# Ordering of the v_cur snapshot in the token loop, and the PE-to-DVE handshake on psO in the expert loop

A Trainium2 kernel in raw Bass, reviewed for correctness before it was run.

## The reference

~~~python
import numpy as np
import jax
import jax.numpy as jnp
def _softmax(x, axis=-1):
    return jax.nn.softmax(x, axis=axis)
def _gelu(x):
    return jax.nn.gelu(x, approximate=True)
def _silu(x):
    return jax.nn.silu(x)
def _sigmoid(x):
    return jax.nn.sigmoid(x)
def _layernorm(x, axis=-1, eps=1e-05):
    m = jnp.mean(x, axis=axis, keepdims=True)
    v = jnp.var(x, axis=axis, keepdims=True)
    return (x - m) / jnp.sqrt(v + eps)
def _scatter_add(tgt, idx, src, axis=0):
    return tgt.at[idx].add(src)
def _segment_sum(src, seg, n):
    return jax.ops.segment_sum(src, seg, n)
kernel_name = 'mk_audio_tower_d1_tok_audfeat512_r4_4d97aa'
def setup_inputs(seed: int=0):
    np.random.seed(seed)
    _w = jnp.asarray
    def _rec_inputs():
        import jax
        import jax.numpy as jnp
        _rk = jax.random.key(seed)
        x = -0.00190633 + 1.00279 * jax.random.normal(jax.random.fold_in(_rk, 1), (16, 750, 7), jnp.float32)
        return x
    x = _rec_inputs()
    def _L0_tok_setup():
        import jax, jax.numpy as jnp
        import numpy as np
        SIG_DEPTH = 4
        def _outer(a, b):
            return (a[:, :, None] * b[:, None, :]).reshape(a.shape[0], -1)
        key = jax.random.key(seed)
        k1, k2 = jax.random.split(key)
        B, L, Cin = (64, 64, 7)
        out_dim = 128
        C = Cin + 1
        sig_channels = sum((C ** k for k in range(1, SIG_DEPTH + 1)))
        inp = jax.random.normal(k1, (B, L, Cin), dtype=jnp.float32)
        W = jax.random.normal(k2, (out_dim, sig_channels), dtype=jnp.float32) * 0.02
        b = jnp.zeros((out_dim,), dtype=jnp.float32)
        return {'inp': inp, 'W': W, 'b': b}
    _L0_tok_all = _L0_tok_setup()
    _L0_tok_in = {k: v for k, v in _L0_tok_all.items() if k in ('W', 'b')}
    del _L0_tok_all
    def _L0_attn_setup():
        import jax, jax.numpy as jnp
        import numpy as np
        B, N_CTX, D_MODEL = (2, 1024, 128)
        key = jax.random.key(seed)
        kx, kw = jax.random.split(key)
        x = jax.random.normal(kx, (B, N_CTX, D_MODEL), dtype=jnp.float32)
        W = jax.random.normal(kw, (D_MODEL, D_MODEL), dtype=jnp.float32) * 0.02
        return {'x': x, 'W': W}
    _L0_attn_all = _L0_attn_setup()
    _L0_attn_in = {k: v for k, v in _L0_attn_all.items() if k in ('W',)}
    del _L0_attn_all
    def _L0_ffn_setup():
        import jax, jax.numpy as jnp
        import numpy as np
        from jax import lax
        N_EXPERTS = 16
        TOP_K = 2
        D_MODEL = 128
        D_FF = 512
        key = jax.random.key(seed)
        ks = jax.random.split(key, 7)
        s_in = 1.0 / np.sqrt(D_MODEL)
        s_ff = 1.0 / np.sqrt(D_FF)
        x = jax.random.normal(ks[0], (2, 512, D_MODEL), dtype=jnp.float32)
        router_w = jax.random.uniform(ks[1], (N_EXPERTS, D_MODEL), jnp.float32, -s_in, s_in)
        router_b = jax.random.uniform(ks[2], (N_EXPERTS,), jnp.float32, -s_in, s_in)
        w1 = jax.random.uniform(ks[3], (N_EXPERTS, D_FF, D_MODEL), jnp.float32, -s_in, s_in)
        b1 = jax.random.uniform(ks[4], (N_EXPERTS, D_FF), jnp.float32, -s_in, s_in)
        w2 = jax.random.uniform(ks[5], (N_EXPERTS, D_MODEL, D_FF), jnp.float32, -s_ff, s_ff)
        b2 = jax.random.uniform(ks[6], (N_EXPERTS, D_MODEL), jnp.float32, -s_ff, s_ff)
        return {'x': x, 'router_w': router_w, 'router_b': router_b, 'w1': w1, 'b1': b1, 'w2': w2, 'b2': b2}
    _L0_ffn_all = _L0_ffn_setup()
    _L0_ffn_in = {k: v for k, v in _L0_ffn_all.items() if k in ('router_w', 'router_b', 'w1', 'b1', 'w2', 'b2')}
    del _L0_ffn_all
    return {'x': x, 'L0_tok_W': _L0_tok_in['W'], 'L0_tok_b': _L0_tok_in['b'], 'L0_attn_W': _L0_attn_in['W'], 'L0_ffn_router_w': _L0_ffn_in['router_w'], 'L0_ffn_router_b': _L0_ffn_in['router_b'], 'L0_ffn_w1': _L0_ffn_in['w1'], 'L0_ffn_b1': _L0_ffn_in['b1'], 'L0_ffn_w2': _L0_ffn_in['w2'], 'L0_ffn_b2': _L0_ffn_in['b2']}
def reference(x, L0_tok_W, L0_tok_b, L0_attn_W, L0_ffn_router_w, L0_ffn_router_b, L0_ffn_w1, L0_ffn_b1, L0_ffn_w2, L0_ffn_b2):
    import jax
    import jax.numpy as jnp
    def _L0_tok_ref(inp, W, b):
        import jax, jax.numpy as jnp
        import numpy as np
        SIG_DEPTH = 4
        def _outer(a, b):
            return (a[:, :, None] * b[:, None, :]).reshape(a.shape[0], -1)
        B, L, Cin = inp.shape
        t = jnp.broadcast_to(jnp.linspace(0.0, 1.0, L, dtype=inp.dtype)[None, :, None], (B, L, 1))
        x = jnp.concatenate([t, inp], axis=-1)
        C = Cin + 1
        d = SIG_DEPTH
        dx = jnp.transpose(x[:, 1:] - x[:, :-1], (1, 0, 2))
        init = tuple((jnp.zeros((B, C ** (k + 1)), x.dtype) for k in range(d)))
        def step(levels, v):
            e = [v]
            for k in range(1, d):
                e.append(_outer(e[-1], v) / (k + 1))
            new = []
            for k in range(d):
                acc = levels[k] + e[k]
                for i in range(k):
                    acc = acc + _outer(levels[i], e[k - 1 - i])
                new.append(acc)
            sig = jnp.concatenate(new, axis=-1)
            return (tuple(new), sig)
        _, sigs = jax.lax.scan(step, init, dx)
        sigs = jnp.transpose(sigs, (1, 0, 2))
        return sigs @ W.T + b
    def _L0_attn_ref(x, W):
        import jax, jax.numpy as jnp
        import numpy as np
        B, N_CTX, D_MODEL = (2, 1024, 128)
        n_ctx = x.shape[-2]
        K = jnp.einsum('bnd,ed->bne', x, W)
        causal = jnp.tril(jnp.ones((n_ctx, n_ctx), dtype=bool))
        mask = jnp.where(causal, 0.0, -jnp.inf).astype(x.dtype)
        scores = jnp.einsum('bqd,bkd->bqk', x, K) + mask
        attn = jax.nn.softmax(scores, axis=-1)
        return x + jnp.einsum('bqk,bkd->bqd', attn, K)
    def _L0_ffn_ref(x, router_w, router_b, w1, b1, w2, b2):
        import jax, jax.numpy as jnp
        import numpy as np
        from jax import lax
        N_EXPERTS = 16
        TOP_K = 2
        D_MODEL = 128
        D_FF = 512
        B, S, D = x.shape
        xt = x.reshape(-1, D)
        logits = xt @ router_w.T + router_b
        probs = jax.nn.softmax(logits, axis=-1)
        topk_p, topk_i = lax.top_k(probs, TOP_K)
        onehot = jax.nn.one_hot(topk_i, N_EXPERTS, dtype=probs.dtype)
        gates = jnp.sum(onehot * topk_p[..., None], axis=1)
        def expert_step(acc, packed):
            w1e, b1e, w2e, b2e, ge = packed
            h = jax.nn.gelu(xt @ w1e.T + b1e, approximate=False)
            y = h @ w2e.T + b2e
            return (acc + y * ge[:, None], None)
        out, _ = lax.scan(expert_step, jnp.zeros_like(xt), (w1, b1, w2, b2, gates.T))
        return out.reshape(B, S, D)
    h = _L0_tok_ref(x, L0_tok_W, L0_tok_b)
    h = h + _L0_attn_ref(_layernorm(h, axis=-1), L0_attn_W)
    h = h + _L0_ffn_ref(_layernorm(h, axis=-1), L0_ffn_router_w, L0_ffn_router_b, L0_ffn_w1, L0_ffn_b1, L0_ffn_w2, L0_ffn_b2)
    return h
_drawn_inputs = setup_inputs
def setup_inputs(seed=0):
    import zlib
    import numpy as np
    out = dict(_drawn_inputs(seed))
    spreads = {'L0_tok_b': (0.0, 2.0)}
    factors = {'L0_attn_W': 28.224,
     'L0_ffn_router_w': 8.0,
     'L0_ffn_router_b': 28.837,
     'L0_ffn_w1': 8.0,
     'L0_ffn_b1': 60.585,
     'L0_ffn_w2': 8.0,
     'L0_ffn_b2': 200.0}
    for name, (base, spread) in spreads.items():
        noise = np.random.default_rng([zlib.crc32(name.encode()), seed]).standard_normal(out[name].shape)
        drawn = base * np.exp(spread * noise) if base else spread * noise
        out[name] = jnp.asarray(drawn.astype(out[name].dtype))
    for name, factor in factors.items():
        out[name] = (out[name] * factor).astype(out[name].dtype)
    return out
~~~

## The kernel before

This version failed with a data race:

~~~text
RaceCondition: Single-core race (core 0)
WRITE(v_cur) without proper synchronization with prior op READ(v_cur) which is DVE instruction #132, but this WRITE is only synchronized with DVE instructions through #131.
Prior Instruction I-1063 : DVE TensorScalarPtr wait:S[ch_w]>=36 out=[dt.float32@dy_set+128:[[256, 128], [1, 128]]] in=[dt.float32@psP_set+896:[[1024, 128], [1, 128]], dt.float32@v_cur_set+47:[[48, 128], [1, 1]], dt.float32@dy_set+128:[[256, 128], [1, 128]]] op0=AluOpType.mult reverse0=False op1=AluOpType.add reverse1=False apply_transpose=False is_tensor_scalar_addr=False is_scalar_tensor_tensor=True is_tensor_tensor_scan=False negate_second_output=False  update:S[weighted]++1
Current Instruction I-1073 : DVE TensorCopy wait:S[loc3_ready]>=8 out=[dt.float32@v_cur_set:[[48, 128], [1, 48]]] in=[dt.float32@v_nxt_set:[[48, 128], [1, 48]]]  update:S[v_cur_ready]++1
~~~

Parts that the change does not touch are left out, as marked.

~~~python
from contextlib import ExitStack
import concourse.bass as bass
from concourse import mybir
F32 = mybir.dt.float32
F32R = mybir.dt.float32r
BF16 = mybir.dt.bfloat16
U32 = mybir.dt.uint32
ALU = mybir.AluOpType
ACT = mybir.ActivationFunctionType
AX = mybir.AxisListType
P = 128
B = 16
STEPS = 749
T = 6
LAST = STEPS - (T - 1) * P
C = 8
D = 128
E = 16
FF = 512
LH = 4
EPS = 1e-5
MASKED = -1e30
MAGIC = float(0x5F3759DF)
GROUPS = [[0, 1, 2], [3], [4], [5]]
PLACE = {0: 0, 2: P, 1: 4 * P, 3: 0, 4: 0, 5: 0}
def after(eng, sem, value):
    if not isinstance(value, int) or value > 0:
        eng.wait_ge(sem, value)
# ... lines 29 to 37 left out
def build(nc, xa, xb, x0, w4, w3x, w3y, tok_b, attn_w, router_w, router_b, w1, b1, w2, b2, out):
    ctx = ExitStack()
    with ctx:
        def sb(name, shape, dt=F32):
            return ctx.enter_context(nc.sbuf_tensor(name, shape, dt))
        def sem(name):
            return ctx.enter_context(nc.semaphore(name))
        BT = B * T
# ... lines 46 to 106 left out
        x2T_all = nc.dram_tensor("x2T_all", [P, BT * P], F32).ap()
# ... lines 108 to 116 left out
        psP = ctx.enter_context(nc.psum_tensor("psP", [P, 2, 512], F32))
        psA = ctx.enter_context(nc.psum_tensor("psA", [P, 2, 512], F32))
        psS = ctx.enter_context(nc.psum_tensor("psS", [P, 512], F32))
        psO = ctx.enter_context(nc.psum_tensor("psO", [P, 512], F32))
        psW = ctx.enter_context(nc.psum_tensor("psW", [P, 1024], F32))
# ... lines 122 to 132 left out
        pack_sum, pack_copied = sem("pack_sum"), sem("pack_copied")
        main_done, weighted = sem("main_done"), sem("weighted")
        rundy_ready, path_sum, h_ready = sem("rundy_ready"), sem("path_sum"), sem("h_ready")
        ch_pre, ch_w, ch_run2, ch_setup = sem("ch_pre"), sem("ch_w"), sem("ch_run2"), sem("ch_setup")
# ... lines 137 to 144 left out
        h_stored, x2T_stored = sem("h_stored"), sem("x2T_stored")
        wl, up, gelu, down, acc = sem("w_loaded"), sem("up"), sem("gelu_done"), sem("down"), sem("acc")
        ups = sem("ups")
        NH = BT * P // 1024
# ... lines 149 to 152 left out
        N_LN = 7 + 12
        N_PRE = 2
        N_FIN = 17
        N_PC = 7
        N_CONST = 15
# ... lines 158 to 198 left out
        def _(pool):
# ... lines 200 to 231 left out
            def run2_of(b):
                pool.wait_ge(inc2_ready, b + 1)
                after(pool, s2_sum, b)
                link = Link(pool, ch_run2, b * (T - 2), T - 2)
                for i in range(T - 1):
# ... lines 237 to 241 left out
            def loc3_of(b, i, v):
                pool.wait_ge(a2_ready, b + 1)
                after(pool, a3_sum, 2 * T * b + 2 * i - 2)
                g.tensor_tensor(loc3[:, i % 2, :].rearrange("p (a c) -> p a c", c=C),
                                c2[:, i, :].unsqueeze(2).broadcast_to([P, 64, C]),
                                v[:, i, :].unsqueeze(1).broadcast_to([P, 64, C]),
                                ALU.mult).then_inc(loc3_ready, 1)
            def rundy_of(b, i):
                pool.wait_ge(weighted, 2 * T * b + 2 * i + 2)
                after(pool, path_sum, b * T + i)
                if i >= 1:
                    pool.wait_ge(rundy_ready, (T - 1) * b + i)
# ... lines 254 to 256 left out
            def save_h(a):
                pool.wait_ge(h_ready, T * a + T)
                after(pool, x2_ready, a)
                after(pool, h_stored, a * 16)
                g.tensor_tensor(h1[:], hb[:], carry[:, 0, 0:1].unsqueeze(2).broadcast_to([P, T, D]), ALU.add).then_inc(h_saved, 1)
            def body(b, tok, att):
# ... lines 263 to 284 left out
        def _(act):
# ... lines 286 to 290 left out
            def hi_of(b, i):
                for h in range(2):
                    act.wait_ge(a3_sum, 2 * T * b + 2 * i + h + 1)
                    if h == 0:
                        after(act, main_done, 2 * T * b + 2 * i - 2)
                        if i == 0:
                            pass
# ... lines 298 to 307 left out
            def h_of(b, i):
                act.wait_ge(path_sum, T * b + i + 1)
                if i == 0:
                    after(act, h_saved, b)
                    after(act, x1_ready, b)
                a_.activation(hb[:, i, :], psS[:, 0:P], ACT.Copy).then_inc(h_ready, 1)
            def x1T_copy(a):
# ... lines 315 to 331 left out
            def x2T_copy(f):
                act.wait_ge(x2T_psum, f + 1)
                after(act, x2T_stored, 16 * f)
                a_.activation(x2T[:], psW[:, 0:T * P], ACT.Copy).then_inc(x2T_ready, 1)
            def router_exp(f):
# ... lines 337 to 374 left out
            NBLK = BT * P // 512
            with act.Fori(0, E) as e:
                with act.Fori(0, NBLK) as n:
                    act.wait_ge(wl, 64 * e + 64)
                    for c in range(4):
                        act.wait_ge(up, (e * NBLK + n) * 4 + c + 1)
                        a_.activation(hT[c], psP[:, c % 2, :], ACT.Gelu,
                                      bias=b1s[:, c:c + 1]).then_inc(gelu, 1)
        @block.vector
        def _(dve):
# ... lines 385 to 397 left out
            d.scalar_tensor_tensor(d1_all[:, 0:n0], v_all[:, 0:n0], 1.0 / 24, xas[:], ALU.mult, ALU.add).then_inc(paths, 1)
            dve.wait_ge(paths, 4)
            dve.wait_ge(consts, N_CONST)
            link(d.tensor_copy(iota16[:], iotai[:]))
            link.end()
            for k in range(6):
                dve.wait_ge(w_hi, k + 1)
                d.tensor_tensor(w4l[:, k, :], wstage[:, k % 2, :], w4h[:, k, :].bitcast(F32),
                                ALU.subtract).then_inc(w_split, 1)
            dve.wait_ge(w_split, 6)
            d.tensor_copy(w4l[64:96, 5, :], w4h[64:96, 5, :].bitcast(F32)).then_inc(w_split, 1)
            def outer(out_, left, right, n, k):
                return d.tensor_tensor(out_, left.unsqueeze(n).broadcast_to(k),
                                       right.unsqueeze(n - 1).broadcast_to(k), ALU.mult)
            def inc2_of(b):
                cols = bass.ds(b * (T * C), T * C)
                flat = v_nxt[:].rearrange("p t c -> p (t c)")
                after(dve, loc3_ready, T * (b - 1) + 2)
                after(dve, s2_sum, b)
                link = Link(dve, ch_pre, b * N_PRE, N_PRE)
                link(d.tensor_scalar(flat, v_all[:, cols], 1.0, None, ALU.mult))
                k4 = [P, T, C, C]
                v4 = v_nxt[:].unsqueeze(2).broadcast_to(k4)
                for src, dst in ((a1_all, inc2), (b1_all, t1), (d1_all, t2)):
                    left = src[:, cols].rearrange("p (t c) -> p t c", c=C).unsqueeze(3).broadcast_to(k4)
                    ins = d.tensor_tensor(dst[:].rearrange("p t (i j) -> p t i j", j=C), left, v4, ALU.mult)
                    if dst is inc2:
                        ins.then_inc(inc2_ready, 1)
                link(ins)
                link.end()
            def a2_of(b):
                s2 = psS[:, 0:T * 64].rearrange("p (t n) -> p t n", n=64)
                dve.wait_ge(s2_sum, b + 1)
                after(dve, loc3_ready, T * b)
                after(dve, pack_sum, T * b)
                link = Link(dve, ch_a2, 3 * b, 3)
                cols = bass.ds(b * (T * C), T * C)
                a1v = a1_all[:, cols].rearrange("p (t c) -> p t c", c=C)
                link(d.tensor_scalar(pack[:, :, 192:200].bitcast(F32R), a1v, 1.0, None, ALU.mult))
                d.tensor_tensor(pack[:, :, 200:208], a1v, pack[:, :, 192:200], ALU.subtract)
                d.tensor_copy(pack[:, :, 224:232], pack[:, :, 192:200])
                d.scalar_tensor_tensor(c2[:], s2, 0.5, t2[:], ALU.mult, ALU.add)
                link(d.tensor_tensor(a2[:], s2, t1[:], ALU.add))
                link(d.tensor_copy(pack[:, :, 0:64].bitcast(F32R), a2[:]))
                d.tensor_tensor(pack[:, :, 64:128], a2[:], pack[:, :, 0:64], ALU.subtract)
                d.tensor_copy(pack[:, :, 128:192], pack[:, :, 0:64]).then_inc(a2_ready, 1)
                link.end()
            def inc3_of(b, i, v):
                after(dve, a3_sum, 2 * T * b + 2 * i - 2)
                d.tensor_tensor(inc3[:, i % 2, :].rearrange("p (a c) -> p a c", c=C),
                                a2[:, i, :].unsqueeze(2).broadcast_to([P, 64, C]),
                                v[:, i, :].unsqueeze(1).broadcast_to([P, 64, C]),
                                ALU.mult).then_inc(inc3_ready, 1)
            def lo_of(b, i):
                for h in range(2):
                    dve.wait_ge(a3_hi, 2 * T * b + 2 * i + h + 1)
                    for k in (2 * h, 2 * h + 1):
                        d.scalar_tensor_tensor(a3l[:, i % 2, k * P:(k + 1) * P],
                                               psA[:, h, (k % 2) * 129:(k % 2) * 129 + P],
                                               carry[:, i, k:k + 1],
                                               a3h[:, i % 2, k * P:(k + 1) * P].bitcast(F32),
                                               ALU.add, ALU.subtract)
                    d.tensor_tensor(carry[:, i + 1, 2 * h:2 * h + 2], psA[:, h, P:P + 130:129],
                                    carry[:, i, 2 * h:2 * h + 2], ALU.add).then_inc(a3_lo, 1)
            def weigh(b, i, h):
                dve.wait_ge(main_done, 2 * T * b + 2 * i + h + 1)
                if h == 0:
                    after(dve, path_sum, T * b + i - 1)
                    if i != 1:
                        after(dve, rundy_ready, (T - 1) * b + max(i - 1, 0))
                acc_ = dy[:, i % 2, :]
                link = Link(dve, ch_w, (2 * T * b + 2 * i + h) * 3, 3)
                for m in range(LH):
                    blk = psP[:, h, m * D:(m + 1) * D]
                    vl = v_cur[:, i, h * LH + m:h * LH + m + 1]
                    if h == 0 and m == 0:
                        ins = d.tensor_scalar(acc_, blk, vl, None, ALU.mult)
                    else:
                        ins = d.scalar_tensor_tensor(acc_, blk, vl, acc_, ALU.mult, ALU.add)
                    if m < LH - 1:
                        link(ins)
                    else:
                        ins.then_inc(weighted, 1)
                if h == 0:
                    dve.wait_ge(weighted, 2 * T * b + 2 * i + 1)
                link.end()
            def norm(link, stats, src, dst, wait=None):
                for i in range(T):
                    ins = d.bn_stats(stats[:, i, :], src[:, i, :])
                link(ins)
                me, m2e, mo, m2o = (stats[:, :, c] for c in (1, 2, 4, 5))
                mean, dif, var, y, t = (nw[:, c, :] for c in range(5))
                yb_ = nw[:, 3, :].bitcast(U32)
                d.tensor_tensor(mean, me, mo, ALU.add)
                d.tensor_tensor(dif, me, mo, ALU.subtract)
                link(d.tensor_tensor(var, m2e, m2o, ALU.add))
                link(d.tensor_tensor(dif, dif, dif, ALU.mult))
                d.tensor_scalar(mean, mean, 0.5, None, ALU.mult)
                link(d.tensor_scalar(var, var, 1.0 / D, EPS, ALU.mult, ALU.add))
                link(d.scalar_tensor_tensor(var, dif, 0.25, var, ALU.mult, ALU.add))
                link(d.tensor_scalar(yb_, var.bitcast(U32), 1, None, ALU.logical_shift_right))
                link(d.tensor_scalar(yb_, yb_, -1.0, MAGIC, ALU.mult, ALU.add))
                for _ in range(3):
                    link(d.tensor_tensor(t, y, y, ALU.mult))
                    link(d.tensor_tensor(t, t, var, ALU.mult))
                    link(d.tensor_scalar(t, t, -0.5, 1.5, ALU.mult, ALU.add))
                    link(d.tensor_tensor(y, y, t, ALU.mult))
                for i in range(T):
                    ins = d.tensor_scalar(dst[:, i, :], src[:, i, :], nw[:, 0, i:i + 1], nw[:, 3, i:i + 1],
                                          ALU.subtract, ALU.mult)
                return ins
            def ln1(a):
                dve.wait_ge(h_ready, T * a + T)
                link = Link(dve, ch_ln1, a * N_LN, N_LN)
                norm(link, st1, hb, x1).then_inc(x1_ready, 1)
                link.end()
            def k_copy(a):
                dve.wait_ge(k_psum, a + 1)
                d.tensor_copy(kk[:, 0:4, :], psO[:].rearrange("p (k e) -> p k e", e=D)).then_inc(k_ready2, 1)
            def negmax_of(a, gi):
                dve.wait_ge(scores, 4 * a + gi + 1)
                for q in GROUPS[gi]:
                    n = (q + 1) * P
                    ins = d.tensor_reduce(negmax[:, q:q + 1], psW[:, PLACE[q]:PLACE[q] + n], AX.X, ALU.max,
                                          negate=True)
                ins.then_inc(negmax_ready, 1)
            def attend(a, gi):
                dve.wait_ge(exp_ready, 4 * a + gi + 1)
                qs = GROUPS[gi]
                link = Link(dve, ch_att, (4 * a + gi) * 2, 2)
                link(d.reciprocal(rinv[:, qs[0]:qs[-1] + 1], rowsum[:, qs[0]:qs[-1] + 1]))
                dve.wait_ge(pv_psum, 4 * a + gi + 1)
                for s, q in enumerate(qs):
                    ins = d.scalar_tensor_tensor(x1[:, q, :], psO[:, s * D:(s + 1) * D], rinv[:, q:q + 1],
                                                 x1[:, q, :], ALU.mult, ALU.add)
                link(ins)
                dve.wait_ge(h_saved, a + 1)
                d.tensor_tensor(h1[:, qs[0]:qs[-1] + 1, :], h1[:, qs[0]:qs[-1] + 1, :],
                                x1[:, qs[0]:qs[-1] + 1, :], ALU.add).then_inc(attended, 1)
                link.end()
            def ln2(a):
                dve.wait_ge(attended, 4 * a + 4)
                link = Link(dve, ch_ln2, a * N_LN, N_LN)
                norm(link, st2, h1, x2).then_inc(x2_ready, 1)
                link.end()
            def router_logits(f):
                dve.wait_ge(logits, f + 1)
                link = Link(dve, ch_fin, f * N_FIN, N_FIN)
                link(d.tensor_tensor(lg[:], psO[:, 0:T * E].rearrange("p (t e) -> p t e", e=E),
                                     rb[:].unsqueeze(1).broadcast_to([P, T, E]), ALU.add))
                link(d.tensor_reduce(r6[:, 0, :], lg[:], AX.X, ALU.max))
                d.tensor_tensor(lg[:], lg[:], r6[:, 0, :].unsqueeze(2).broadcast_to([P, T, E]),
                                ALU.subtract).then_inc(lg_ready, 1)
                return link
            def gates_of(f, link):
                def wide(x):
                    return x.unsqueeze(2).broadcast_to([P, T, E])
                dve.wait_ge(pr_ready, f + 1)
                link(d.tensor_reduce(r6[:, 1, :], pr[:], AX.X, ALU.add))
                link(d.reciprocal(r6[:, 2, :], r6[:, 1, :]))
                link(d.tensor_tensor(pr[:], pr[:], wide(r6[:, 2, :]), ALU.mult))
                left = pr[:]
                for n in range(2):
                    link(d.tensor_reduce(r6[:, 3 + n, :], left, AX.X, ALU.max))
                    link(d.tensor_tensor(sel[:, 0, :, :], left, wide(r6[:, 3 + n, :]), ALU.is_lt))
                    link(d.scalar_tensor_tensor(sel[:, 0, :, :], sel[:, 0, :, :], float(E), iota16[:],
                                                ALU.mult, ALU.add))
                    link(d.tensor_reduce(r6[:, 5, :], sel[:, 0, :, :], AX.X, ALU.min))
                    link(d.tensor_tensor(sel[:, 1 + n, :, :], iota16[:], wide(r6[:, 5, :]), ALU.is_equal))
                    if n == 0:
                        link(d.scalar_tensor_tensor(lg[:], sel[:, 1, :, :], -2.0, pr[:], ALU.mult, ALU.add))
                        left = lg[:]
                link(d.tensor_tensor(sel[:, 1, :, :], sel[:, 1, :, :], sel[:, 2, :, :], ALU.add))
                d.tensor_tensor(gates[:, bass.ds(f * T, T), :], sel[:, 1, :, :], pr[:], ALU.mult)\
                    .then_inc(gates_ready, 1)
                link.end()
            def body(b, tok, att, fin):
                a, f = b - 1, b - 2
                if tok:
                    after(dve, loc3_ready, T * b + 2)
                    d.tensor_copy(v_cur[:], v_nxt[:]).then_inc(v_cur_ready, 1)
                    dve.wait_ge(v_cur_ready, b + 1)
                link = None
                for i in range(T):
                    if tok:
                        if i + 1 < T:
                            lo_of(b, i + 1)
                        if i + 2 < T:
                            inc3_of(b, i + 2, v_cur)
                        if i == 2:
                            inc2_of(b + 1)
                        if i == T - 1:
                            a2_of(b + 1)
                            inc3_of(b + 1, 0, v_nxt)
                            inc3_of(b + 1, 1, v_nxt)
                        weigh(b, i, 0)
                    if att and i == 0:
                        ln1(a)
                    if att and i == 1:
                        k_copy(a)
                    if tok:
                        weigh(b, i, 1)
                    if fin and i == 0:
                        link = router_logits(f)
                    if fin and i == 1:
                        gates_of(f, link)
                    if att and i >= 1:
                        if i >= 2:
                            attend(a, i - 2)
                        if i - 1 < 4:
                            negmax_of(a, i - 1)
                if att:
                    ln2(a)
                if tok:
                    lo_of(b + 1, 0)
            inc2_of(0)
            a2_of(0)
            inc3_of(0, 0, v_nxt)
            inc3_of(0, 1, v_nxt)
            lo_of(0, 0)
            body(0, True, False, False)
            body(1, True, True, False)
            with dve.Fori(2, B) as b:
                body(b, True, True, True)
            body(B, False, True, True)
            gates_of(B - 1, router_logits(B - 1))
            dve.wait_ge(gates_ready, B)
            dve.wait_ge(h_stored, 16 * B)
            NBLK = BT * P // 512
            with dve.Fori(0, E) as e:
                with dve.Fori(0, NBLK) as n:
                    dve.wait_ge(wl, 64 * e + 64)
                    for c in range(4):
                        tile = n * 4 + c
                        dve.wait_ge(down, (e * NBLK + n) * 4 + c + 1)
                        d.tensor_tensor(yb, psO[:, c * D:(c + 1) * D], b2s, ALU.add).then_inc(ch_moe, 1)
                        dve.wait_ge(ch_moe, (e * NBLK + n) * 4 + c + 1)
                        hh = h_all[:, bass.ds(tile, 1), :].rearrange("p a d -> p (a d)")
                        d.scalar_tensor_tensor(hh, yb,
                                               gates[:, bass.ds(tile, 1), bass.ds(e, 1)].rearrange("p a c -> p (a c)"),
                                               hh, ALU.mult, ALU.add).then_inc(acc, 1)
                        dve.wait_ge(acc, (e * NBLK + n) * 4 + c + 1)
        @block.tensor
        def _(pe):
            t_ = nc.tensor
            pe.wait_ge(consts, N_CONST)
            def s2_of(b):
                pe.wait_ge(inc2_ready, b + 1)
                pe.wait_ge(run2_ready, b + 1)
                after(pe, h_ready, T * (b - 1) + 4)
                o = psS[:, 0:T * 64]
                t_.matmul(o, before[:, 0:P], inc2[:].rearrange("p t n -> p (t n)"), start=True, stop=False)
                t_.matmul(o, ones[:], run2[:].rearrange("p t n -> p (t n)"), start=False, stop=True)\
                    .then_inc(s2_sum, 1)
            def a3_of(b, i):
                pe.wait_ge(inc3_ready, T * b + i + 1)
                pe.wait_ge(loc3_ready, T * b + i + 1)
                after(pe, a3_lo, 2 * T * b + 2 * i)
                for k in range(4):
                    o = psA[:, k // 2, (k % 2) * 129:(k % 2) * 129 + 129]
                    t_.matmul(o, inc3[:, i % 2, k * P:(k + 1) * P], before[:], start=True, stop=False)
                    ins = t_.matmul(o[:, 0:P], loc3[:, i % 2, k * P:(k + 1) * P], ident[:], is_transpose=True,
                                    start=False, stop=True)
                    if k % 2:
                        ins.then_inc(a3_sum, 1)
            def pack_of(b, i):
                pe.wait_ge(a2_ready, b + 1)
                after(pe, h_ready, T * b + (-1, 0, 0, 1, 2, 3)[i])
                after(pe, pack_copied, T * b + i)
                t_.transpose(psS[:, 0:P], pack[:, i, 0:P], ident[:])
                t_.transpose(psS[:, P:2 * P], pack[:, i, P:2 * P], ident[:]).then_inc(pack_sum, 1)
            def main_of(b, i, h):
                after(pe, weighted, 2 * T * b + 2 * i + h - 1)
                if h == 0:
                    pe.wait_ge(a3_lo, 2 * T * b + 2 * i + 2)
                    pe.wait_ge(pack_copied, T * b + i + 1)
                o = psP[:, h, :]
                cols = slice(h * 512, h * 512 + 512)
                first = True
                for k in range(4):
                    hi, lo = (x[:, i % 2, k * P:(k + 1) * P] for x in (a3h, a3l))
                    for left, right in ((lo, w4h), (hi, w4l), (hi, w4h)):
                        t_.matmul(o, left, right[:, k, cols], start=first, stop=False)
                        first = False
                t_.matmul(o, packT[:, i % 2, P:2 * P], w4l[:, 5, cols], start=False, stop=False)
                t_.matmul(o, packT[:, i % 2, 0:P], w4h[:, 4, cols], start=False, stop=True)\
                    .then_inc(main_done, 1)
            def path_of(b, i):
                pe.wait_ge(weighted, 2 * T * b + 2 * i + 2)
                if i >= 1:
                    pe.wait_ge(rundy_ready, (T - 1) * b + i)
                if i <= 3:
                    pe.wait_ge(pack_copied, T * b + i + 3)
                elif i == 4:
                    pe.wait_ge(a2_ready, b + 2)
                else:
                    pe.wait_ge(pack_copied, T * (b + 1) + 1)
                o = psS[:, 0:P]
                run = bias0[:] if i == 0 else rundy[:, i % 2, :]
                t_.matmul(o, upto[:], dy[:, i % 2, :], start=True, stop=False)
                t_.matmul(o, ones[:], run, start=False, stop=True).then_inc(path_sum, 1)
            def x1T_of(a):
                pe.wait_ge(x1_ready, a + 1)
                for i in range(T):
                    ins = t_.transpose(psW[:, i * P:(i + 1) * P], x1[:, i, :], ident[:])
                ins.then_inc(x1T_psum, 1)
            def k_of(a):
                pe.wait_ge(x1T_ready, a + 1)
                after(pe, lg_ready, a)
                t_.matmul(psW[:, 0:512], waT[:], x1T[:, 0:512], start=True, stop=True)
                t_.matmul(psW[:, 512:768], waT[:], x1T[:, 512:768], start=True, stop=True)
                for i in range(T):
                    o = psO[:, i * D:(i + 1) * D] if i < 4 else psW[:, (i + 2) * D:(i + 3) * D]
                    ins = t_.matmul(o, x1T[:, i * P:(i + 1) * P], waT[:], start=True, stop=True)
                ins.then_inc(k_psum, 1)
            def scores_of(a, gi):
                if gi == 0:
                    pe.wait_ge(k_ready, a + 1)
                    pe.wait_ge(k_ready2, a + 1)
                else:
                    pe.wait_ge(pT_ready, 4 * a + gi)
                for q in GROUPS[gi]:
                    base, n = PLACE[q], q * P
                    left = x1T[:, q * P:(q + 1) * P]
                    for c0 in range(0, n, 512):
                        c1 = min(c0 + 512, n)
                        t_.matmul(psW[:, base + c0:base + c1], left, kT[:, c0:c1], start=True, stop=True)
                    o = psW[:, base + n:base + n + P]
                    t_.matmul(o, left, kT[:, n:n + P], start=True, stop=False)
                    ins = t_.matmul(o, ident16[:], future[:], start=False, stop=True)
                ins.then_inc(scores, 1)
            def pT_of(a, gi):
                pe.wait_ge(exp_ready, 4 * a + gi + 1)
                for q in GROUPS[gi]:
                    for k in range(q + 1):
                        c = PLACE[q] + k * P
                        ins = t_.transpose(psW[:, c:c + P], probs[:, c:c + P], ident[:])
                ins.then_inc(pT_psum, 1)
            def pv_of(a, gi):
                pe.wait_ge(pT_ready, 4 * a + gi + 1)
                if gi == 0:
                    pe.wait_ge(k_ready2, a + 1)
                else:
                    pe.wait_ge(attended, 4 * a + gi)
                for s, q in enumerate(GROUPS[gi]):
                    for k in range(q + 1):
                        c = PLACE[q] + k * P
                        ins = t_.matmul(psO[:, s * D:(s + 1) * D], probsT[:, c:c + P], kk[:, k, :],
                                        start=(k == 0), stop=(k == q))
                ins.then_inc(pv_psum, 1)
            def x2T_of(f):
                pe.wait_ge(x2_ready, f + 1)
                for i in range(T):
                    ins = t_.transpose(psW[:, i * P:(i + 1) * P], x2[:, i, :], ident[:])
                ins.then_inc(x2T_psum, 1)
            def logits_of(f):
                pe.wait_ge(x2T_ready, f + 1)
                pe.wait_ge(attended, 4 * f + 4)
                for i in range(T):
                    ins = t_.matmul(psO[:, i * E:(i + 1) * E], x2T[:, i * P:(i + 1) * P], rwT[:],
                                    start=True, stop=True)
                ins.then_inc(logits, 1)
            def body(b, tok, att, fin):
                a, f = b - 1, b - 2
                if att:
                    path_of(a, T - 1)
                for i in range(T):
                    if tok:
                        if i + 1 < T:
                            a3_of(b, i + 1)
                            pack_of(b, i + 1)
                        else:
                            s2_of(b + 1)
                        main_of(b, i, 0)
                        if i >= 1:
                            path_of(b, i - 1)
                    if fin and i == 0:
                        x2T_of(f)
                    if att:
                        if i == 1:
                            k_of(a)
                        if i >= 2:
                            pT_of(a, i - 2)
                    if tok:
                        main_of(b, i, 1)
                    if fin and i == 0:
                        logits_of(f)
                    if att:
                        if i == 0:
                            x1T_of(a)
                        if i >= 2:
                            pv_of(a, i - 2)
                        if 1 <= i < 5:
                            scores_of(a, i - 1)
                if tok:
                    a3_of(b + 1, 0)
                    pack_of(b + 1, 0)
            pe.wait_ge(ld, 16 * 7)
            s2_of(0)
            a3_of(0, 0)
            pack_of(0, 0)
            pe.wait_ge(w_split, 7)
            body(0, True, False, False)
            body(1, True, True, False)
            with pe.Fori(2, B) as b:
                body(b, True, True, True)
            body(B, False, True, True)
            x2T_of(B - 1)
            logits_of(B - 1)
            pe.wait_ge(x2T_stored, 16 * B)
            pe.wait_ge(gates_ready, B)
            NBLK = BT * P // 512
            with pe.Fori(0, E) as e:
                with pe.Fori(0, NH) as n2:
                    pe.wait_ge(wl, 64 * e + 64)
                    for u in range(2):
                        done = (e * NBLK + n2 * 2 + u) * 4
                        pe.wait_ge(xl[u], 16 * (e * NH + n2 + 1))
                        for c in range(4):
                            if c >= 2:
                                pe.wait_ge(gelu, done + c - 1)
                            ins = t_.matmul(psP[:, c % 2, :], w1s[:, c * P:(c + 1) * P],
                                      x2T_blk[:, u, :], start=True, stop=True).then_inc(up, 1)
                        pe.wait_ge(gelu, done + 4)
                        pe.wait_ge(acc, done)
                        for s in range(4):
                            for c in range(4):
                                ins = t_.matmul(psO[:, s * D:(s + 1) * D], hT[c][:, s * P:(s + 1) * P], w2s[:, c, :],
                                                start=(c == 0), stop=(c == 3))
                            ins.then_inc(down, 1)
                    t_.matmul(psW[:, 0:2], ident[:], ident[:, 0:2], start=True, stop=True).then_inc(ups, 1)
def kernel(x, L0_tok_W, L0_tok_b, L0_attn_W, L0_ffn_router_w, L0_ffn_router_b, L0_ffn_w1, L0_ffn_b1,
           L0_ffn_w2, L0_ffn_b2):
    import numpy as np
    import concourse.bacc as bacc
    from concourse.bass_utils import run_bass_kernel_spmd
    f32 = np.float32
    x = np.asarray(x)
    n = STEPS + 1
    time = np.arange(n, dtype=f32) * f32(1.0 / STEPS)
    time[-1] = 1.0
    path = np.concatenate([np.broadcast_to(time[:, None, None], (n, B, 1)), x.transpose(1, 0, 2)], axis=2)
    path = np.pad(path, ((0, T * P + 1 - n), (0, 0), (0, 0)), mode="edge")
    def tiles(a):
        return np.ascontiguousarray(a.reshape(T, P, B, C).transpose(1, 2, 0, 3).reshape(P, B * T * C))
    W = np.asarray(L0_tok_W)
    W1t, W2t, W3t, W4t = (W[:, lo:lo + C ** k].T.reshape(-1, C * D)
                          for k, lo in ((1, 0), (2, C), (3, C + C ** 2), (4, C + C ** 2 + C ** 3)))
    gap = np.zeros((15, C * D), f32)
    w3y = np.concatenate([W3t, W2t, W2t, W1t, gap, W2t, W1t, np.zeros((23, C * D), f32)])
    w1 = np.asarray(L0_ffn_w1).transpose(0, 2, 1)
    w2 = np.asarray(L0_ffn_w2).transpose(0, 2, 1).reshape(E, FF // P, P, D).transpose(0, 2, 1, 3)
    arrays = {
        "xa": tiles(path[:-1]), "xb": tiles(path[1:]), "x0": path[0].reshape(1, B * C),
        "w4": W4t, "w3x": np.concatenate([W3t, W3t]), "w3y": w3y, "tok_b": np.asarray(L0_tok_b)[None],
        "attn_w": np.asarray(L0_attn_W).T, "router_w": np.asarray(L0_ffn_router_w).T,
        "router_b": np.asarray(L0_ffn_router_b)[None],
        "w1": w1, "b1": np.asarray(L0_ffn_b1).reshape(E, FF // P, P).transpose(0, 2, 1),
        "w2": w2, "b2": np.asarray(L0_ffn_b2),
    }
    arrays = {k: np.ascontiguousarray(a) for k, a in arrays.items()}
    nc = bacc.Bacc("TRN2", target_bir_lowering=False, num_devices=1)
    aps = {k: nc.dram_tensor(k, a.shape, mybir.dt.from_np(a.dtype), kind="ExternalInput").ap()
           for k, a in arrays.items()}
    out = nc.dram_tensor("out", (B, STEPS, D), F32, kind="ExternalOutput").ap()
    build(nc, out=out, **aps)
    return run_bass_kernel_spmd(nc, [arrays], core_ids=[0]).results[0]["out"]
~~~

## The change

The kernel fuses a signature tokenizer, causal attention and a 16-expert MoE, with hand-written semaphores between the engines. This version makes the DVE wait for the last weighting instruction of the previous batch before it overwrites `v_cur` with `v_nxt`. In the expert loop, PE now signals `down` once per 512-token block, after all four output slices are in `psO`. The DVE waits for that block count before it reads any slice, so the two engines use the bank in turn.

~~~diff
--- before.py
+++ after.py
@@ -574,8 +574,9 @@
             def body(b, tok, att, fin):
                 a, f = b - 1, b - 2
                 if tok:
                     after(dve, loc3_ready, T * b + 2)
+                    after(dve, weighted, 2 * T * b)
                     d.tensor_copy(v_cur[:], v_nxt[:]).then_inc(v_cur_ready, 1)
                     dve.wait_ge(v_cur_ready, b + 1)
                 link = None
                 for i in range(T):
@@ -628,9 +629,9 @@
                 with dve.Fori(0, NBLK) as n:
                     dve.wait_ge(wl, 64 * e + 64)
                     for c in range(4):
                         tile = n * 4 + c
-                        dve.wait_ge(down, (e * NBLK + n) * 4 + c + 1)
+                        dve.wait_ge(down, (e * NBLK + n) + 1)
                         d.tensor_tensor(yb, psO[:, c * D:(c + 1) * D], b2s, ALU.add).then_inc(ch_moe, 1)
                         dve.wait_ge(ch_moe, (e * NBLK + n) * 4 + c + 1)
                         hh = h_all[:, bass.ds(tile, 1), :].rearrange("p a d -> p (a d)")
                         d.scalar_tensor_tensor(hh, yb,
@@ -823,9 +824,9 @@
                         for s in range(4):
                             for c in range(4):
                                 ins = t_.matmul(psO[:, s * D:(s + 1) * D], hT[c][:, s * P:(s + 1) * P], w2s[:, c, :],
                                                 start=(c == 0), stop=(c == 3))
-                            ins.then_inc(down, 1)
+                        ins.then_inc(down, 1)
                     t_.matmul(psW[:, 0:2], ident[:], ident[:, 0:2], start=True, stop=True).then_inc(ups, 1)
 def kernel(x, L0_tok_W, L0_tok_b, L0_attn_W, L0_ffn_router_w, L0_ffn_router_b, L0_ffn_w1, L0_ffn_b1,
            L0_ffn_w2, L0_ffn_b2):
     import numpy as np
~~~

## The check

The check is the build for the chip, then a run in the instruction-level simulator with its race detector on. The run must end, and the outputs must be finite and agree with the reference within bounds. The ways it can end:

A. it passes
B. a data race: two accesses to the same memory (SBUF, PSUM or DRAM) that nothing orders, a PSUM bank conflict among them
C. a semaphore race: a wait that different increments can meet, or an increment or clear that is not ordered with a wait and can change what the wait sees
D. deadlock or hang: instructions wait on each other for ever, whether the build finds the cycle, the simulator stops, or the run times out
E. NaN or inf turns up in an output or on the way
F. wrong values: finite, but they differ from the reference by more than the check allows
G. a read of memory that was never written or still holds another tile's data, or an access out of bounds
H. the build refuses the kernel: no space, an operand or instruction that the hardware rules do not allow, or a check of the builder such as low-precision accumulation
I. the chip stops the program with an error

## The review, before the run

**v_cur, the reported race.** The unsynchronised read was `v_cur_set+47`, the last instruction of `weigh(0, 5, 1)`. That instruction increments `weighted`.
- Each batch gives T * 2 = 12 increments, so after batch b-1 the count is 12b.
- `after(dve, weighted, 2 * T * b)` asks for exactly 12b: 12 at b=1, 24 at b=2, skipped at b=0. All increments come from earlier DVE instructions, so it cannot block.
- The `inc3_of(..., v_cur)` reads come earlier in DVE order and are covered. Between the last `weigh` and the copy come `attend`, `ln2` and `lo_of(b+1, 0)`, and none touches `v_cur`.
- Pool reads are covered by `loc3_ready >= T*b+2`: four uses of `v_cur` plus two of `v_nxt` from the new batch.

**v_nxt.** `inc2_of(b+1)` overwrites it at i == 2. The copy is fenced by `dve.wait_ge(v_cur_ready, b + 1)`. Pool is fenced by `loc3_ready` at `T * (b - 1) + 2`, evaluated with b+1. Safe.

**down and psO.** `psO` is 512 fp32 columns, one 2 KiB bank. The Trainium skill's PSUM page says that two engines in one bank and quadrant collide even at disjoint columns. The old per-slice signal let the DVE read slice 0 while PE wrote slice 1.
- `ins.then_inc(down, 1)` now follows the s loop, so it sits on the s=3, c=3 matmul, once per u.
- PE counts blocks as `e*NBLK + n2*2 + u` with NH=12 and NBLK=24. The DVE waits for `(e * NBLK + n) + 1`. Both total 384.
- All four c iterations reuse one threshold, which is harmless.
- The next block's `psO` writes wait on `acc >= done`, four per finished block, so every DVE read has ended. There is no cycle: block 0 waits for acc >= 0.

**Rest of the expert loop.** `psP` banks alternate. c=2 and c=3 wait for gelu `done+1` and `done+2`, and the next block starts after `done+4`. `hT` is overwritten only after a later `up`, which PE issues after the earlier down matmuls. `yb` is fenced by `ch_moe` and `acc`. The `psW` matmul behind `ups` has no reader.

**psS, the most crowded bank.** The order is `s2_of(b+1)`, `path_of(b,4)`, `pack_of(b+1,0)`, `path_of(b,5)`, `pack_of(b+1,1)`. The waits are `h_ready` 6b+4, `a2_ready` b+2, `h_ready` 6b+5, `pack_copied` 6(b+1)+1 and `h_ready` 6(b+1). Each names the last reader.

**psP, psA, psW, psO in the token loop.** `main_of` waits for the previous `weigh` of the same h. `a3_of` waits for both `a3_lo`. Scores, exponentials and transposes on `psW` alternate through `negmax_ready`, `exp_ready` and `pT_ready`. `k_of` waits for `lg_ready >= a`, and `logits_of` waits for `attended`.

**dy.** `weigh(b,i,0)` waits for `path_sum` 6b+i-1 and for `rundy_ready`. The DVE's own earlier writes are fenced by the h == 0 wait on `weighted`.

**Link counts.** N_LN is 7+12=19, N_FIN is 2+3+11+1=17, a2 is 3 and weigh is 3 per call. All match.

**Numerics and shapes.** The change alters neither. The second `start=True` in a `psA` bank comes after the first group there has finished.

**Least trust.** The weight and `x2T_blk` reload code is not shown. If a reload still waited for `down` in units of four per block, it would hang. `acc` and `ups` are the natural signals, and both are unchanged. The earlier failure stopped at batch 1, so the steady loop and the expert phase have less evidence behind them.

Chances: A 0.63, B 0.16, C 0.03, D 0.06, E 0.02, F 0.06, G 0.02, H 0.01, I 0.01.

Forecast: A.

## The result

The version passed the check.

## Why

**v_cur.** The earlier failure names the pair. The prior read is at `v_cur_set+47` with `wait:S[ch_w]>=36`. Element 47 of a 6 by 8 row is step 5, column 7, so this is the last instruction of `weigh(0, 5, 1)`. The write is the copy with `wait:S[loc3_ready]>=8`, which is `T * b + 2` at b = 1.

`Link` counts only the first three instructions of a `weigh` call. The fourth signals through `ins.then_inc(weighted, 1)`, and DVE itself waits for that only `if h == 0:`. After the final h = 1 call of batch 0 nothing held the copy back for that call's fourth instruction. That is why the tool found it synchronised only through #131.

The new line is `after(dve, weighted, 2 * T * b)`. Each batch gives 6 steps times 2 halves, or 12 increments, so 12b is exactly the count after the last `weigh` of batch b-1. One less would leave the reported read open. One more would ask for an increment that stands after the copy in the same DVE stream, and DVE would wait for ever.

Pool's reads of `v_cur` rest on `after(dve, loc3_ready, T * b + 2)`, which is unchanged. `dve.wait_ge(v_cur_ready, b + 1)` ends the copy's read of `v_nxt` before `inc2_of` can write it again; Pool's reads of `v_nxt` rest on the `loc3_ready` wait in `inc2_of`.

**psO in the expert loop.** All four 128-column slices share one bank. The Trainium skill's PSUM page says that two engines at one bank and quadrant collide even at disjoint columns. Under the former signal, DVE could read slice 0 while PE wrote slice 1.

Now `ins.then_inc(down, 1)` stands after the s loop, on the matmul with s = 3 and c = 3. DVE waits with `dve.wait_ge(down, (e * NBLK + n) + 1)`. PE gives 16 * 12 * 2 = 384 increments, and the last DVE wait asks for 15 * 24 + 23 + 1 = 384.

In the other direction, `pe.wait_ge(acc, done)` holds PE until four `acc` increments per finished block have come. Each of those follows the `psO` read of its slice.

Both sides had to change together. With only the PE side changed, the former threshold at block 0, c = 1 is 2. PE would have given 1, and before giving another it would wait for `acc` of 4 while `acc` stood at 1, which is a hang. With only the DVE side changed, the count is 4 after block 0 while block 1 asks for 2, so DVE could read block 1 before it was written. Neither variant was run.

**Later phases.** The earlier run stopped at the copy that opens batch 1. The passing run is therefore the first evidence shown for the `Fori(2, B)` loop and the expert phase. The block order in `psS` and the alternation in `psP` agree with the written counts, and the run found no fault in them.

**Not settled.** The `v_cur` line alone, with the old `down` signal, was not run. The need for the `down` change follows from the bank rule and the code, not from a tool message. The Pool calls of `loc3_of` and the reloads of expert weights are in lines left out, so their order is known only through the pass.

## On a chip

A chip run is not shown. `a3_of` adds a transpose to a matmul's sum with `is_transpose=True` and `start=False`; the Trainium skill's PSUM page says that transposes of 1- or 2-byte elements never accumulate and does not say outright that 4-byte ones do, and the dtype of `loc3` is in lines left out. Whether the chip adds there as the simulator did therefore stays open.

## The review in hindsight

The forecast was right. Two steps decided it. The first tied `v_cur_set+47` to the last `weigh` of the batch and found that `2 * T * b` is exactly the count at that point, reached by earlier DVE instructions only. The second counted `down` on both sides as 384 and closed the reverse direction with `acc`.

There is one small flaw. The statement that Pool makes four uses of `v_cur` and two of `v_nxt` reads as checked, although the Pool calls are in lines left out; the threshold `T * b + 2` only suggests it. It does not touch the verdict. The line on `dy` holds: the h == 0 wait of step i-1 asks for `2 * T * b + 2 * i - 1`, which also covers the last DVE write to the same slot at step i-2, while the readers on PE and Pool are covered by `path_sum` and `rundy_ready`.

## What to carry to other kernels

When a chain helper counts all but the last instruction of a group, ask who waits for that last one before its operands are overwritten, on the same engine too. When a signal is moved out of a loop, recompute the waiting side's threshold and compare the totals over every trip. When two engines share a PSUM bank, check in both directions that neither can touch any column of it while the other does, because the PSUM page sets the collision unit at bank and quadrant, not at column. A race report stops the run at the first fault, so later phases remain untested until a run reaches them.
